# Rescheduling the routing, norm-statistics and ranking work among the slots of the attention pipeline's step

A Trainium2 kernel in raw Bass, reviewed for correctness before it was run.

## The reference

~~~python
import numpy as np
import jax
import jax.numpy as jnp
def _softmax(x, axis=-1):
    return jax.nn.softmax(x, axis=axis)
def _gelu(x):
    return jax.nn.gelu(x, approximate=True)
def _silu(x):
    return jax.nn.silu(x)
def _sigmoid(x):
    return jax.nn.sigmoid(x)
def _layernorm(x, axis=-1, eps=1e-05):
    m = jnp.mean(x, axis=axis, keepdims=True)
    v = jnp.var(x, axis=axis, keepdims=True)
    return (x - m) / jnp.sqrt(v + eps)
def _scatter_add(tgt, idx, src, axis=0):
    return tgt.at[idx].add(src)
def _segment_sum(src, seg, n):
    return jax.ops.segment_sum(src, seg, n)
kernel_name = 'mk_lm_tower_d1_tok_ids768_r4_4f48ef'
def setup_inputs(seed: int=0):
    np.random.seed(seed)
    _w = jnp.asarray
    def _rec_inputs():
        import jax
        import jax.numpy as jnp
        _rk = jax.random.key(seed)
        x = jax.random.randint(jax.random.fold_in(_rk, 1), (8, 512), 0, 25426, jnp.int32)
        fside_BS_values = jax.random.uniform(jax.random.fold_in(_rk, 21), (8, 512), jnp.float32, 0.0, 0.999927)
        return (x, fside_BS_values)
    x, fside_BS_values = _rec_inputs()
    def _L0_tok_setup():
        import jax, jax.numpy as jnp
        import numpy as np
        V, H, S, B = (25426, 192, 512, 8)
        DK = 64
        NUM_K = 4
        def _ln(x, g, b, eps):
            m = jnp.mean(x, axis=-1, keepdims=True)
            v = jnp.mean(jnp.square(x - m), axis=-1, keepdims=True)
            return (x - m) * jax.lax.rsqrt(v + eps) * g + b
        def _qgelu(x):
            return x * jax.nn.sigmoid(1.702 * x)
        key = jax.random.key(seed)
        ks = list(jax.random.split(key, 32))
        def nrm(k, shape, scale=0.02):
            return jax.random.normal(k, shape, dtype=jnp.float32) * scale
        inp = {}
        inp['input_ids'] = jax.random.randint(ks[0], (B, S), 0, V, dtype=jnp.int32)
        inp['values'] = jax.random.uniform(ks[1], (B, S), dtype=jnp.float32)
        inp['word_emb'] = nrm(ks[2], (V, H))
        inp['tok_type_emb'] = nrm(ks[3], (2, H))
        inp['pos_emb'] = nrm(ks[4], (S, H))
        names = ['promoter', 'co_exp', 'gene_family', 'peca_grn']
        for i, n in enumerate(names):
            inp[n + '_k'] = nrm(ks[5 + 3 * i], (V, DK), 1.0)
            inp[n + '_W'] = nrm(ks[6 + 3 * i], (DK, H))
            inp[n + '_b'] = jnp.zeros((H,), jnp.float32)
        cat_in = H * (1 + NUM_K) + 1
        inp['cat_fc_W'] = nrm(ks[20], (cat_in, H))
        inp['cat_fc_b'] = jnp.zeros((H,), jnp.float32)
        inp['cat_ln_g'] = jnp.ones((H,), jnp.float32)
        inp['cat_ln_b'] = jnp.zeros((H,), jnp.float32)
        inp['cat_proj_W'] = nrm(ks[21], (H, H))
        inp['cat_proj_b'] = jnp.zeros((H,), jnp.float32)
        inp['ln_g'] = jnp.ones((H,), jnp.float32)
        inp['ln_b'] = jnp.zeros((H,), jnp.float32)
        inp['homologous_index'] = jax.random.permutation(ks[22], jnp.arange(V, dtype=jnp.int32))
        return inp
    _L0_tok_all = _L0_tok_setup()
    _L0_tok_in = {k: v for k, v in _L0_tok_all.items() if k in ('word_emb', 'tok_type_emb', 'pos_emb', 'promoter_k', 'promoter_W', 'promoter_b', 'co_exp_k', 'co_exp_W', 'co_exp_b', 'gene_family_k', 'gene_family_W', 'gene_family_b', 'peca_grn_k', 'peca_grn_W', 'peca_grn_b', 'cat_fc_W', 'cat_fc_b', 'cat_ln_g', 'cat_ln_b', 'cat_proj_W', 'cat_proj_b', 'ln_g', 'ln_b', 'homologous_index')}
    del _L0_tok_all
    def _L0_attn_setup():
        import jax, jax.numpy as jnp
        import numpy as np
        ALPHA = 0.35
        def _round_ln_pow2(x):
            y = jnp.floor(jnp.log2(x))
            up = x - 2.0 ** y > 2.0 ** (y + 1.0) - x
            return 2.0 ** (y + up.astype(x.dtype))
        key = jax.random.key(seed)
        k1, k2, k3, k4, k5 = jax.random.split(key, 5)
        B, N, C = (64, 197, 192)
        return {'x': jax.random.normal(k1, (B, N, C), dtype=jnp.float32), 'qkv_weight': jax.random.normal(k2, (3 * C, C), dtype=jnp.float32) * 0.02, 'qkv_bias': jax.random.normal(k3, (3 * C,), dtype=jnp.float32) * 0.02, 'proj_weight': jax.random.normal(k4, (C, C), dtype=jnp.float32) * 0.02, 'proj_bias': jax.random.normal(k5, (C,), dtype=jnp.float32) * 0.02}
    _L0_attn_all = _L0_attn_setup()
    _L0_attn_in = {k: v for k, v in _L0_attn_all.items() if k in ('qkv_weight', 'qkv_bias', 'proj_weight', 'proj_bias')}
    del _L0_attn_all
    def _L0_ffn_setup():
        import jax, jax.numpy as jnp
        import numpy as np
        D_MODEL, D_FF, N_EXPERTS, TOP_K = (192, 768, 8, 2)
        B, S = (2, 256)
        LN_EPS = 1e-05
        def _layernorm(x, gamma, beta):
            mu = jnp.mean(x, axis=-1, keepdims=True)
            var = jnp.mean(jnp.square(x - mu), axis=-1, keepdims=True)
            return (x - mu) * jax.lax.rsqrt(var + LN_EPS) * gamma + beta
        key = jax.random.key(seed)
        k1, k2, k3, k4 = jax.random.split(key, 4)
        return {'hidden_states': jax.random.normal(k1, (B, S, D_MODEL), dtype=jnp.float32), 'ln_gamma': jnp.ones((D_MODEL,), dtype=jnp.float32), 'ln_beta': jnp.zeros((D_MODEL,), dtype=jnp.float32), 'router_w': jax.random.normal(k2, (D_MODEL, N_EXPERTS), dtype=jnp.float32) * 0.02, 'w1': jax.random.normal(k3, (N_EXPERTS, D_MODEL, D_FF), dtype=jnp.float32) * 0.02, 'w2': jax.random.normal(k4, (N_EXPERTS, D_FF, D_MODEL), dtype=jnp.float32) * 0.02}
    _L0_ffn_all = _L0_ffn_setup()
    _L0_ffn_in = {k: v for k, v in _L0_ffn_all.items() if k in ('ln_gamma', 'ln_beta', 'router_w', 'w1', 'w2')}
    del _L0_ffn_all
    return {'x': x, 'fside_BS_values': fside_BS_values, 'L0_tok_word_emb': _L0_tok_in['word_emb'], 'L0_tok_tok_type_emb': _L0_tok_in['tok_type_emb'], 'L0_tok_pos_emb': _L0_tok_in['pos_emb'], 'L0_tok_promoter_k': _L0_tok_in['promoter_k'], 'L0_tok_promoter_W': _L0_tok_in['promoter_W'], 'L0_tok_promoter_b': _L0_tok_in['promoter_b'], 'L0_tok_co_exp_k': _L0_tok_in['co_exp_k'], 'L0_tok_co_exp_W': _L0_tok_in['co_exp_W'], 'L0_tok_co_exp_b': _L0_tok_in['co_exp_b'], 'L0_tok_gene_family_k': _L0_tok_in['gene_family_k'], 'L0_tok_gene_family_W': _L0_tok_in['gene_family_W'], 'L0_tok_gene_family_b': _L0_tok_in['gene_family_b'], 'L0_tok_peca_grn_k': _L0_tok_in['peca_grn_k'], 'L0_tok_peca_grn_W': _L0_tok_in['peca_grn_W'], 'L0_tok_peca_grn_b': _L0_tok_in['peca_grn_b'], 'L0_tok_cat_fc_W': _L0_tok_in['cat_fc_W'], 'L0_tok_cat_fc_b': _L0_tok_in['cat_fc_b'], 'L0_tok_cat_ln_g': _L0_tok_in['cat_ln_g'], 'L0_tok_cat_ln_b': _L0_tok_in['cat_ln_b'], 'L0_tok_cat_proj_W': _L0_tok_in['cat_proj_W'], 'L0_tok_cat_proj_b': _L0_tok_in['cat_proj_b'], 'L0_tok_ln_g': _L0_tok_in['ln_g'], 'L0_tok_ln_b': _L0_tok_in['ln_b'], 'L0_tok_homologous_index': _L0_tok_in['homologous_index'], 'L0_attn_qkv_weight': _L0_attn_in['qkv_weight'], 'L0_attn_qkv_bias': _L0_attn_in['qkv_bias'], 'L0_attn_proj_weight': _L0_attn_in['proj_weight'], 'L0_attn_proj_bias': _L0_attn_in['proj_bias'], 'L0_ffn_ln_gamma': _L0_ffn_in['ln_gamma'], 'L0_ffn_ln_beta': _L0_ffn_in['ln_beta'], 'L0_ffn_router_w': _L0_ffn_in['router_w'], 'L0_ffn_w1': _L0_ffn_in['w1'], 'L0_ffn_w2': _L0_ffn_in['w2']}
def reference(x, fside_BS_values, L0_tok_word_emb, L0_tok_tok_type_emb, L0_tok_pos_emb, L0_tok_promoter_k, L0_tok_promoter_W, L0_tok_promoter_b, L0_tok_co_exp_k, L0_tok_co_exp_W, L0_tok_co_exp_b, L0_tok_gene_family_k, L0_tok_gene_family_W, L0_tok_gene_family_b, L0_tok_peca_grn_k, L0_tok_peca_grn_W, L0_tok_peca_grn_b, L0_tok_cat_fc_W, L0_tok_cat_fc_b, L0_tok_cat_ln_g, L0_tok_cat_ln_b, L0_tok_cat_proj_W, L0_tok_cat_proj_b, L0_tok_ln_g, L0_tok_ln_b, L0_tok_homologous_index, L0_attn_qkv_weight, L0_attn_qkv_bias, L0_attn_proj_weight, L0_attn_proj_bias, L0_ffn_ln_gamma, L0_ffn_ln_beta, L0_ffn_router_w, L0_ffn_w1, L0_ffn_w2):
    import jax
    import jax.numpy as jnp
    def _L0_tok_ref(input_ids, values, word_emb, tok_type_emb, pos_emb, promoter_k, promoter_W, promoter_b, co_exp_k, co_exp_W, co_exp_b, gene_family_k, gene_family_W, gene_family_b, peca_grn_k, peca_grn_W, peca_grn_b, cat_fc_W, cat_fc_b, cat_ln_g, cat_ln_b, cat_proj_W, cat_proj_b, ln_g, ln_b, homologous_index):
        import jax, jax.numpy as jnp
        import numpy as np
        V, H, S, B = (25426, 192, 512, 8)
        DK = 64
        NUM_K = 4
        def _ln(x, g, b, eps):
            m = jnp.mean(x, axis=-1, keepdims=True)
            v = jnp.mean(jnp.square(x - m), axis=-1, keepdims=True)
            return (x - m) * jax.lax.rsqrt(v + eps) * g + b
        def _qgelu(x):
            return x * jax.nn.sigmoid(1.702 * x)
        emb_warmup_alpha = 1.0
        seq_len = input_ids.shape[1]
        we = word_emb[input_ids]
        v = values[..., None].astype(jnp.float32)
        ids_shifted = homologous_index[input_ids]
        parts = [we, v]
        for tab, W, b in ((promoter_k, promoter_W, promoter_b), (co_exp_k, co_exp_W, co_exp_b), (gene_family_k, gene_family_W, gene_family_b), (peca_grn_k, peca_grn_W, peca_grn_b)):
            e = jnp.einsum('bsd,dh->bsh', tab[ids_shifted], W) + b
            parts.append(emb_warmup_alpha * e)
        x = jnp.concatenate(parts, axis=-1)
        h = jnp.einsum('bsc,ch->bsh', x, cat_fc_W) + cat_fc_b
        h = _ln(h, cat_ln_g, cat_ln_b, 1e-05)
        h = _qgelu(h)
        h = jnp.einsum('bsh,hk->bsk', h, cat_proj_W) + cat_proj_b
        emb = h + tok_type_emb[0] + pos_emb[:seq_len]
        emb = _ln(emb, ln_g, ln_b, 1e-12)
        return emb
    def _L0_attn_ref(x, qkv_weight, qkv_bias, proj_weight, proj_bias):
        import jax, jax.numpy as jnp
        import numpy as np
        ALPHA = 0.35
        def _round_ln_pow2(x):
            y = jnp.floor(jnp.log2(x))
            up = x - 2.0 ** y > 2.0 ** (y + 1.0) - x
            return 2.0 ** (y + up.astype(x.dtype))
        B, N, C = x.shape
        num_heads = 12
        head_dim = C // num_heads
        scale = head_dim ** (-0.5)
        global_max_x = jnp.abs(x).max(axis=(0, 1))
        max_weight = jnp.abs(qkv_weight).max(axis=0)
        channel_scale = _round_ln_pow2(global_max_x ** ALPHA / max_weight ** (1.0 - ALPHA))
        x_smoothed = x / channel_scale[None, None, :]
        weight_smoothed = qkv_weight * channel_scale[None, :]
        h = jnp.einsum('bnc,mc->bnm', x_smoothed, weight_smoothed) + qkv_bias
        qkv = h.reshape(B, N, 3, num_heads, head_dim).transpose(2, 0, 3, 1, 4)
        q, k, v = (qkv[0], qkv[1], qkv[2])
        attn = jnp.einsum('bhnd,bhmd->bhnm', q, k) * scale
        attn = jax.nn.softmax(attn, axis=-1)
        out = jnp.einsum('bhnm,bhmd->bhnd', attn, v)
        out = out.transpose(0, 2, 1, 3).reshape(B, N, C)
        out = jnp.einsum('bnc,mc->bnm', out, proj_weight) + proj_bias
        return out
    def _L0_ffn_ref(hidden_states, ln_gamma, ln_beta, router_w, w1, w2):
        import jax, jax.numpy as jnp
        import numpy as np
        D_MODEL, D_FF, N_EXPERTS, TOP_K = (192, 768, 8, 2)
        B, S = (2, 256)
        LN_EPS = 1e-05
        def _layernorm(x, gamma, beta):
            mu = jnp.mean(x, axis=-1, keepdims=True)
            var = jnp.mean(jnp.square(x - mu), axis=-1, keepdims=True)
            return (x - mu) * jax.lax.rsqrt(var + LN_EPS) * gamma + beta
        Bz, Sz, D = hidden_states.shape
        residual = hidden_states
        x = _layernorm(hidden_states, ln_gamma, ln_beta)
        tokens = x.reshape(-1, D)
        T = tokens.shape[0]
        logits = tokens @ router_w
        probs = jax.nn.softmax(logits, axis=-1)
        topw, topi = jax.lax.top_k(probs, TOP_K)
        topw = topw / jnp.sum(topw, axis=-1, keepdims=True)
        gates = jnp.zeros((T, N_EXPERTS), dtype=tokens.dtype)
        gates = gates.at[jnp.arange(T)[:, None], topi].set(topw)
        h = jnp.einsum('td,edf->etf', tokens, w1)
        h = jax.nn.silu(h)
        y = jnp.einsum('etf,efd->etd', h, w2)
        out = jnp.einsum('te,etd->td', gates, y)
        return residual + out.reshape(Bz, Sz, D)
    h = _L0_tok_ref(x, fside_BS_values, L0_tok_word_emb, L0_tok_tok_type_emb, L0_tok_pos_emb, L0_tok_promoter_k, L0_tok_promoter_W, L0_tok_promoter_b, L0_tok_co_exp_k, L0_tok_co_exp_W, L0_tok_co_exp_b, L0_tok_gene_family_k, L0_tok_gene_family_W, L0_tok_gene_family_b, L0_tok_peca_grn_k, L0_tok_peca_grn_W, L0_tok_peca_grn_b, L0_tok_cat_fc_W, L0_tok_cat_fc_b, L0_tok_cat_ln_g, L0_tok_cat_ln_b, L0_tok_cat_proj_W, L0_tok_cat_proj_b, L0_tok_ln_g, L0_tok_ln_b, L0_tok_homologous_index)
    h = h + _L0_attn_ref(_layernorm(h, axis=-1), L0_attn_qkv_weight, L0_attn_qkv_bias, L0_attn_proj_weight, L0_attn_proj_bias)
    h = h + _L0_ffn_ref(_layernorm(h, axis=-1), L0_ffn_ln_gamma, L0_ffn_ln_beta, L0_ffn_router_w, L0_ffn_w1, L0_ffn_w2)
    return h
_drawn_inputs = setup_inputs
def setup_inputs(seed=0):
    import zlib
    import numpy as np
    out = dict(_drawn_inputs(seed))
    spreads = {'L0_tok_promoter_b': (0.0, 0.1),
     'L0_tok_co_exp_b': (0.0, 0.1),
     'L0_tok_gene_family_b': (0.0, 0.1),
     'L0_tok_peca_grn_b': (0.0, 0.1),
     'L0_tok_cat_fc_b': (0.0, 0.1),
     'L0_tok_cat_ln_g': (1.0, 0.2),
     'L0_tok_cat_ln_b': (0.0, 0.1),
     'L0_tok_cat_proj_b': (0.0, 0.1),
     'L0_tok_ln_g': (1.0, 0.2),
     'L0_tok_ln_b': (0.0, 0.1),
     'L0_ffn_ln_gamma': (1.0, 0.6),
     'L0_ffn_ln_beta': (0.0, 2.0)}
    factors = {'L0_attn_qkv_bias': 8.0, 'L0_attn_proj_bias': 3.078}
    for name, (base, spread) in spreads.items():
        noise = np.random.default_rng([zlib.crc32(name.encode()), seed]).standard_normal(out[name].shape)
        drawn = base * np.exp(spread * noise) if base else spread * noise
        out[name] = jnp.asarray(drawn.astype(out[name].dtype))
    for name, factor in factors.items():
        out[name] = (out[name] * factor).astype(out[name].dtype)
    return out
~~~

## The kernel before

This version passed the check below.

Parts that the change does not touch are left out, as marked.

~~~python
from contextlib import ExitStack
import concourse.bass as bass
from concourse import mybir
F32 = mybir.dt.float32
BF16 = mybir.dt.bfloat16
I32 = mybir.dt.int32
ALU = mybir.AluOpType
ACT = mybir.ActivationFunctionType
AX = mybir.AxisListType
ds = bass.ds
P = 128
NB, S = 8, 512
TPB = S // P
NT = NB * TPB
H = 192
HC = H // 2
DK, NTAB = 64, 4
NH, HD = 12, 16
HG = 4
NG = NH // HG
E, FF = 8, 768
FC = FF // P
FH = FF // 2
CAP = NB * S
DU = 8
DT = 2 * NB * S // P + E
QP = 6
QPARTS = (0, 0, 1, 0, 2, 1)
KPARTS = (0, 1, 0, 2, 0, 1)
QROWS = QP * HD
NEG = 2
ROUTING = 2600
ALPHA = 0.35
SCALE = HD ** -0.5
FUSED = ((64, 0, 1), (0, 1, 2), (64, 2, 2), (0, 3, 3))
C_ID, C_TRI, C_ONE, C_LOW, C_CAP, C_F, C_PAD, C_TOK = 0, 128, 256, 384, 448, 456, 528, 529
C_PADTOK = C_TOK + NT
C_END = C_PADTOK + 1
# ... lines 39 to 50 left out
def build_program(nc, a, out_ext):
    ctx = ExitStack()
    with ctx:
        def sb(name, shape, dt=F32):
            return ctx.enter_context(nc.sbuf_tensor(name, shape, dt))
        def sem(name):
            return ctx.enter_context(nc.semaphore(name))
        qkd = nc.dram_tensor("qk_parts", [2, 3, P, 3, S], BF16, kind="Internal").ap()
        lists = nc.dram_tensor("expert_lists", [E * CAP + P, 2], F32, kind="Internal").ap()
        xrows = nc.dram_tensor("expert_input_rows", [NB * S + P, H], F32, kind="Internal").ap()
# ... lines 61 to 80 left out
        KS = part(2 * NH * S // 2).bitcast(BF16).rearrange("p (b h s) -> p b h s", b=2, h=NH)
        QS = part(2 * NH * S // 2).bitcast(BF16).rearrange("p (b h s) -> p b h s", b=2, h=NH)
        PT = part(2 * HG * S).rearrange("p (b h s) -> p b h s", b=2, h=HG)
        VV = part(2 * TPB * NH * 32).rearrange("p (b t h d) -> p b t h d", b=2, t=TPB, h=NH)
        xs = part(2 * 2 * S).rearrange("p (b k s) -> p b k s", b=2, k=2)
        at = NH * S
        G = part(4 * 512).rearrange("p (b n) -> p b n", b=4)
        GT = part(2 * 512).rearrange("p (b n) -> p b n", b=2)
# ... lines 89 to 105 left out
        OT = sb("OT", [P, 2, NG, S])
# ... lines 107 to 121 left out
        ps = ctx.enter_context(nc.psum_tensor("ps", [P, 8, 512], F32))
# ... lines 123 to 206 left out
        def a_pe(e):
# ... lines 208 to 220 left out
            def step(i, k):
# ... lines 222 to 237 left out
                if t := tile_of(i, k, 1):
# ... lines 239 to 241 left out
                    for c in range(4):
                        K = P if c < 3 else 66
# ... lines 244 to 476 left out
        R = 23
        R_DIF, R_SEL, R_SLOT = 2, 14, 17
# ... lines 479 to 489 left out
        XG = parts[:, :, :, :].rearrange("p b j s -> p (b j s)").bitcast(F32).rearrange("p (b n) -> p b n", b=DU)
# ... lines 491 to 493 left out
        Y = sums[:, 0:2 * H].rearrange("p (b n) -> p b n", b=2)
# ... lines 495 to 510 left out
        SB = 3
        S1, S2, PVB, MISC = 0, SB, 6, 7
        NS = TPB * HG
# ... lines 514 to 535 left out
        def upto(n, most):
            return max(0, min(n, most)) if isinstance(n, int) else n
        def qk_job(e, i, kb, b, m, free):
            e.wait_ge(xs_ready, 2 * b + 2)
# ... lines 540 to 553 left out
        def b_pe(e):
# ... lines 555 to 569 left out
                e.wait_ge(exp_done, NS * n + HG * kt + HG)
                if kt == 0:
                    after(e, pvs_ready, n)
                for h in range(HG):
                    mm = e.matmul(ps[32 * h:32 * h + 32, PVB, :], VV[:, kb, kt, HG * g + h, :], PT[:, kt % 2, h, :],
                                  start=kt == 0, stop=kt == TPB - 1)
                mm.then_inc(pv_done, 1)
            def turn(rt, hf):
                _, p, b = rt
                e.wait_ge(xff_ready, 2 * b + hf + 1)
                for t in range(2):
                    for kt in range(2):
                        m = e.transpose(ps[0:HC, MISC, P * (2 * t + kt):P * (2 * t + kt) + P],
                                        xf[:, p, 2 * hf + t, HC * kt:HC * kt + HC], ident)
                m.then_inc(xt4_done, 1)
            def logits(rt):
                e.wait_ge(xt4_ready, 2 * rt[2] + 2)
                for t in range(TPB):
                    for kt in range(2):
                        m = e.matmul(ps[:, MISC, E * t:E * t + E], xfT[0:HC, t, kt, :], wr[:, kt, :], start=kt == 0, stop=kt == 1)
                m.then_inc(lg_done, 1)
            def ranks(rt):
                _, p, b = rt
                one = const[:, C_ONE:C_ONE + P]
                e.wait_ge(route, R * b + R_SEL)
                e.matmul(ps[:, MISC, 0:TPB * E], const[:, C_TRI:C_TRI + P],
                         sel[:, p, :, :].rearrange("p t n -> p (t n)"), start=True, stop=False)
                for t in range(1, TPB):
                    e.matmul(ps[:, MISC, E * t:TPB * E], one,
                             sel[:, p, 0:TPB - t, :].rearrange("p t n -> p (t n)"), start=False, stop=False)
                e.matmul(ps[:, MISC, 0:TPB * E], one, cum[:, p, :].unsqueeze(1).broadcast_to((P, TPB, E)),
                         start=False, stop=True).then_inc(rank_done, 1)
            def step(i, kb):
                b = 2 * i + kb - 1
                nxt, att, prv = (batch_of(i, kb, lag) for lag in range(3))
                rt = batch_of(i, kb, 4)
                had = lambda lag: upto(b + 1 - lag, NB)
                pending = [(qk_copied, 6 * had(0)), (v_ready, 2 * had(0)), (nmt_ready, upto(3 * b - 1, NB * NG)),
                           (h2_ready, 2 * had(2))]
                if isinstance(i, int):
                    pending += [(xt4_ready, 2 * had(4)), (route, R * (had(4) - 1) + R_SLOT)]
                else:
                    pending = [(h2_ready, 2 * had(2))]
                def free():
                    for which, n in pending:
                        after(e, which, n)
                def job(which, n):
                    pending[:] = [(which, n)]
                for g in range(3):
                    cur, neg, old, last = (group_of(i, 3 * kb + g, lag) for lag in (3, 4, 5, 6))
                    if att and g == 0:
                        e.wait_ge(stack_in[att[1]], 192 * (att[0] + 1))
                    if att and g == 2:
                        e.wait_ge(v_ready, 2 * att[2] + 2)
                    if old:
                        e.wait_ge(neg_in[old[1] % 2], 32 * (3 * old[0] + old[1] // 2 + 1))
                    for k in range(8):
                        if cur:
                            p1(cur[2], cur[1], 2 * k)
                        if old:
                            p2(old[2], old[1], 2 * k)
                        if cur:
                            p1(cur[2], cur[1], 2 * k + 1)
                        if old:
                            p2(old[2], old[1], 2 * k + 1)
                        if k == 1 and last:
                            pv(last[2], last[1], 3)
                        if k in (3, 5, 7) and old:
                            pv(old[2], old[1], k // 2 - 1)
                        if k == 2 and neg:
                            ng, nm = neg[2], neg[1]
                            e.wait_ge(np_ready, ng + 1)
                            free()
                            for t in range(TPB):
                                mm = e.transpose(ps[0:2 * HG, MISC, 0:S // 2].bitcast(BF16)[:, P * t:P * t + P],
                                                 npt[:, nm % 2, t, :], identb[:, :])
                            mm.then_inc(nt_done, 1)
                            job(nmt_ready, ng + 1)
                        if rt and g == 0 and k in (1, 3):
                            free()
                            turn(rt, k // 2)
                            job(xt4_ready, 2 * rt[2] + k // 2 + 1)
                        if nxt:
                            if g == 0 and k in (4, 5, 6):
                                qk_job(e, *nxt, k - 4, free)
                                job(qk_copied, 6 * nxt[2] + 2 * (k - 3))
                            if g == 2 and k in (3, 4):
                                v_job(e, *nxt, k - 3, free)
                                job(v_ready, 2 * nxt[2] + k - 2)
                        if rt and g == 0 and k == 7:
                            free()
                            logits(rt)
                            job(route, R * rt[2] + R_DIF)
                        if rt and g == 2 and k == 0:
                            free()
                            ranks(rt)
                            job(route, R * rt[2] + R_SLOT)
                        if prv and g == 2 and k in (5, 7):
                            jj = (k - 5) // 2
                            pi, pk, pb = prv
                            e.wait_ge(ot_ready, 3 * pb + 3)
                            free()
                            for t in range(2):
                                sl = slice(P * (2 * jj + t), P * (2 * jj + t) + P)
                                for gg in range(NG):
                                    mm = e.matmul(ps[:, MISC, H * t:H * t + H], OT[:, pk, gg, sl], wo[:, gg, :],
                                                  start=gg == 0, stop=gg == NG - 1)
                            mm.then_inc(op_done[pk], 1)
                            job(h2_ready, 2 * pb + jj + 1)
            b_steps(e, step)
            e.wait_ge(route, R * NB)
            e.matmul(ps[:, PVB, 0:E], const[:, C_ONE:C_ONE + P], cum[:, NB % 2, :], start=True, stop=True).then_inc(cnt_done, 1)
        def qk_evac(e, m, i, kb):
            x = 6 * i + 3 * kb + m
            p = (3 * kb + m) % 2
            e.wait_ge(qk_done, x + 1)
            after(e, parts_ready, x - 1)
            e.activation(qk32[:, p, :], ps[:, MISC, :], ACT.Copy).then_inc(qk_copied, 1)
            if isinstance(x, int):
                if x >= 2:
                    e.wait_ge(stored[(m - 2) % 3], 16 * ((x - 2) // 3 + 1))
            else:
                e.wait_ge(stored[(m - 2) % 3], 16 * (2 * i + kb + (m - 2) // 3 + 1))
            e.activation(parts[:, p, 0, :], ps[:, MISC, :], ACT.Copy).then_inc(qk_copied, 1)
        def v_evac(e, jj, kb, x, used):
            e.wait_ge(v_done, x + 1)
            after(e, pv_done, used)
            e.activation(VV[:, kb, 2 * jj:2 * jj + 2, :, 0:HD],
                         ps[:, MISC, 0:2 * H].rearrange("p (t h d) -> p t h d", t=2, h=NH), ACT.Copy).then_inc(v_ready, 1)
        def b_act(e):
            smoothing_act(e)
            def norm(n, b):
                e.wait_ge(mv4_ready[n], TPB * b + TPB)
                e.activation(lv4[:, n, :], mv4[:, n, :, 1], ACT.Ln, bias=eps[:, 0:1]).then_inc(log4[n], 1)
                e.wait_ge(log4[n], b + 1)
                e.activation(rs4[:, n, :], lv4[:, n, :], ACT.Exp, scale=-0.5).then_inc(rs4_ready[n], 1)
            def route_act(g, k, i, kb, nm, rt):
                if rt and g == 0 and k in (1, 3):
                    hf = k // 2
                    e.wait_ge(xt4_done, 2 * rt[2] + hf + 1)
                    after(e, lg_done, rt[2])
                    e.activation(xfT[0:HC, 2 * hf:2 * hf + 2, :, :],
                                 ps[0:HC, MISC, :].rearrange("p (t k n) -> p t k n", t=2, k=2), ACT.Copy).then_inc(xt4_ready, 1)
                if nm and g == 0 and k == 7:
                    norm(0, nm[2])
                if nm and g == 1 and k in (0, 1):
                    b = nm[2]
                    e.wait_ge(aff_ready[0], 2 * b + 2)
                    after(e, xhat_ready, TPB * b)
                    gate(e)
                    for t in range(2 * k, 2 * k + 2):
                        e.activation(hs[:, t, :], hall[:, ds(TPB * b + t, 1), :].rearrange("p a n -> p (a n)"),
                                     ACT.Identity, bias=nmr[:, 0, t:t + 1], scale=rs4[:, 0, t:t + 1]).then_inc(hs_ready, 1)
                if rt and g == 1 and k == 1:
                    e.wait_ge(route, R * rt[2] + R_DIF)
                    e.activation(probs[:, :, :], dif[:, :, :], ACT.Exp).then_inc(rexp, 1)
                if nm and g == 1 and k in (6, 7):
                    b = nm[2]
                    e.wait_ge(hs_ready, TPB * b + TPB)
                    gate(e)
                    for t in range(2 * (k - 6), 2 * (k - 6) + 2):
                        x = hall[:, ds(TPB * b + t, 1), :].rearrange("p a n -> p (a n)")
                        e.activation(x, x, ACT.Identity, bias=nmr[:, 0, t:t + 1], scale=rp1[:, t:t + 1]).then_inc(res_ready, 1)
                if nm and g == 2 and k == 1:
                    norm(1, nm[2])
                if nm and g == 2 and k in (6, 7):
                    ni, p, b = nm
                    e.wait_ge(aff_ready[1], b + 1)
                    after(e, x_out[p], 16 * ni)
                    after(e, xt4_done, 2 * (b - 1))
                    for t in range(2 * (k - 6), 2 * (k - 6) + 2):
                        e.activation(xf[:, p, t, :], hs[:, t, :], ACT.Identity, bias=nmr[:, 1, t:t + 1],
                                     scale=rs4[:, 1, t:t + 1]).then_inc(xhat_ready, 1)
            def step(i, kb):
                nxt, nm, rt = batch_of(i, kb, 0), batch_of(i, kb, 3), batch_of(i, kb, 4)
                for g in range(3):
                    neg, old, last = (group_of(i, 3 * kb + g, lag) for lag in (4, 5, 6))
                    for k in range(8):
                        if old:
                            n, m = old[2], old[1]
                            for x in (2 * k, 2 * k + 1):
                                kt, h = x // HG, x % HG
                                e.wait_ge(p2_done, NS * n + x + 1)
                                if h == 0:
                                    after(e, pv_done, 4 * n + kt - 1)
                                e.activation(PT[:, kt % 2, h, :], ps[:, S2 + (NS * m + x) % SB, :],
                                             ACT.Exp, scale=SCALE).then_inc(exp_done, 1)
                        if k == 1 and last:
                            e.wait_ge(pv_done, 4 * last[2] + 4)
                            after(e, ot_ready, last[2])
                            e.activation(pvs[:, :], ps[:, PVB, :], ACT.Copy).then_inc(pvs_ready, 1)
                        if k == 2 and neg:
                            e.wait_ge(nt_done, neg[2] + 1)
                            after(e, neg_in[neg[1] % 2], 32 * (3 * neg[0] + neg[1] // 2))
                            e.activation(nmT[:, neg[1] % 2, :], ps[0:2 * HG, MISC, 0:S // 2].bitcast(BF16),
                                         ACT.Copy).then_inc(nmt_ready, 1)
                        if k == 3 and last:
                            if isinstance(i, int) and last[2] == 0:
                                e.wait_ge(c_pad, 64)
                            e.wait_ge(shf_done, last[2] + 1)
                            e.activation(sums[:, :], sums[:, :], ACT.Ln).then_inc(sum_log, 1)
                            e.wait_ge(sum_log, last[2] + 1)
                            e.activation(rsum[:, :], sums[:, :], ACT.Exp, scale=-1.0).then_inc(rsum_ready, 1)
                        if k == 3 and neg:
                            e.wait_ge(nmt_ready, neg[2] + 1)
                            nk, ng = neg[1] // 3, neg[1] % 3
                            for pt in range(NEG):
                                e.dma_start(QS[QROWS + pt:QROWS + pt + 1, nk, HG * ng:HG * ng + HG, :],
                                            nmT[HG * pt:HG * pt + HG, neg[1] % 2, :]).then_inc(neg_in[neg[1] % 2], 16)
                        if nxt:
                            if g == 0 and k in (4, 5, 6):
                                qk_evac(e, k - 4, nxt[0], nxt[1])
                            if g == 2 and k in (3, 4):
                                v_evac(e, k - 3, nxt[1], 2 * nxt[2] + k - 3, 4 * NG * (nxt[2] - 1))
                        route_act(g, k, i, kb, nm, rt)
            b_steps(e, step)
        def split(e, i, kb, m):
            x = 6 * i + 3 * kb + m
            p = (3 * kb + m) % 2
            e.wait_ge(qk_copied, 2 * x + 2)
            after(e, parts_ready, x)
            e.tensor_tensor(rest[:, :], qk32[:, p, :], parts[:, p, 0, :], ALU.subtract).then_inc(rest_done, 1)
            e.wait_ge(rest_done, x + 1)
            gate(e)
            e.tensor_copy(parts[:, p, 1, :], rest[:, :]).then_inc(mid_done, 1)
            e.wait_ge(mid_done, x + 1)
            e.tensor_tensor(parts[:, p, 2, :], rest[:, :], parts[:, p, 1, :], ALU.subtract).then_inc(parts_ready, 1)
        def b_pool(e):
            e.memset(VV[:, :, :, :, HD:32], 1.0).then_inc(b_fill, 1)
            e.wait_ge(b_fill, 1)
            e.memset(KS[QROWS:QROWS + NEG, :, :, :], 1.0).then_inc(b_fill, 1)
            e.wait_ge(b_fill, 2)
            e.memset(xs[HC:HC + 1, :, 1, :], 1.0).then_inc(b_fill, 1)
            e.wait_ge(b_fill, 3)
            e.memset(zero, 0.0).then_inc(c_zero, 1)
            e.wait_ge(c_zero, 1)
            e.memset(pad_entry[:, 0:1], 0.0).then_inc(c_zero, 1)
            e.wait_ge(c_zero, 2)
            e.tensor_copy(pad_entry[:, 1:2], const[:, C_PADTOK:C_PADTOK + 1]).then_inc(c_zero, 1)
            def gamma_beta(p, b, hf):
                x = xf[:, p, 2 * hf:2 * hf + 2, :]
                c = c5[:, :, :]
                e.wait_ge(xhat_ready, TPB * b + 2 * hf + 2)
                after(e, xff_ready, 2 * b + hf)
                e.tensor_tensor(c, x, lnp[:, 4, :].unsqueeze(1).broadcast_to((P, 2, H)), ALU.mult).then_inc(c5_done, 1)
                e.wait_ge(c5_done, 2 * b + hf + 1)
                e.tensor_tensor(x, c, lnp[:, 5, :].unsqueeze(1).broadcast_to((P, 2, H)), ALU.add).then_inc(xff_ready, 1)
            def before_it(b):
                e.wait_ge(route, R * b + 7)
                low = const[:, C_LOW:C_LOW + E * E].unsqueeze(1).broadcast_to((P, TPB, E * E))
                eqt = equal.rearrange("p (t e) -> p t e", t=TPB)
                e.tensor_tensor(eqt, eqt, low, ALU.mult).then_inc(route, 1)
                e.wait_ge(route, R * b + 8)
                e.tensor_tensor(above, above, equal, ALU.add).then_inc(route, 1)
            def step(i, kb):
                nxt, nm, rt = batch_of(i, kb, 0), batch_of(i, kb, 3), batch_of(i, kb, 4)
                if nxt and not (isinstance(i, int) and nxt[2] == 0):
                    for m in range(3):
                        split(e, nxt[0], nxt[1], m)
                if rt:
                    before_it(rt[2])
                if nm:
                    gamma_beta(nm[1], nm[2], 0)
                    gamma_beta(nm[1], nm[2], 1)
                if rt:
                    e.wait_ge(slots_ready, rt[2] + 1)
# ... lines 836 to 843 left out
        def b_sync(e):
# ... lines 845 to 868 left out
            def step(i, kb):
                nxt, nm, rt = batch_of(i, kb, 0), batch_of(i, kb, 3), batch_of(i, kb, 4)
                if rt:
                    b = rt[2]
                    e.wait_ge(xff_ready, 2 * b + 2)
                    e.dma_start(xrows[ds(S * b, S), :].rearrange("(t p) c -> p t c", p=P), xf[:, rt[1], :, :]).then_inc(x_out[rt[1]], 16)
                if nxt:
                    stacks(nxt[0], nxt[1])
                if nm:
                    b = nm[2]
                    e.wait_ge(res_ready, TPB * b + TPB)
                    e.dma_start(out_ext[ds(S * b, S), :].rearrange("(t p) c -> p t c", p=P),
                                hall[:, ds(TPB * b, TPB), :]).then_inc(res_out, 16)
            b_steps(e, step)
        def b_dve(e):
# ... lines 884 to 888 left out
            def sums4(n, b, hf):
                for t in (2 * hf, 2 * hf + 1):
                    if n == 0:
                        gate(e)
                        e.bn_stats(st4[:, 0, t, :], hall[:, ds(TPB * b + t, 1), :].rearrange("p a n -> p (a n)")).then_inc(bn4[0], 1)
                    else:
                        e.wait_ge(hs_ready, TPB * b + TPB)
                        gate(e)
# ... lines 897 to 903 left out
            def offsets(n, b):
# ... lines 905 to 907 left out
                if n == 0:
                    e.tensor_scalar(rp1, rs4[:, 0, :], 1.0, None, ALU.add).then_inc(aff_ready[0], 1)
                e.scalar_tensor_tensor(nmr[:, n, :], mv4[:, n, :, 0], -1.0, rs4[:, n, :], ALU.mult, ALU.mult).then_inc(aff_ready[n], 1)
            def choose(part, i, p, b):
                n = (0, 2, 5, 9)[part]
                def did(ins):
                    nonlocal n
                    n += 1
                    ins.then_inc(route, 1)
                def have(k):
                    e.wait_ge(route, R * b + k)
                if part == 0:
                    lg = ps[:, MISC, 0:TPB * E].rearrange("p (t n) -> p t n", t=TPB)
                    e.wait_ge(lg_done, b + 1)
                    did(e.tensor_reduce(mx, lg, AX.X, ALU.max))
                    have(1)
                    did(e.tensor_tensor(dif, lg, spread(mx), ALU.subtract))
                    return
                if part == 1:
                    e.wait_ge(rexp, b + 1)
                    did(e.tensor_reduce(sm, probs, AX.X, ALU.add))
                    have(3)
                    did(e.reciprocal(rs, sm))
                    have(4)
                    did(e.tensor_tensor(probs, probs, spread(rs), ALU.mult))
                    return
                ab = above.rearrange("p (t e f) -> p t e f", t=TPB, e=E)
                if part == 2:
                    q4 = probs.unsqueeze(2).broadcast_to((P, TPB, E, E))
                    p4 = probs.unsqueeze(3).broadcast_to((P, TPB, E, E))
                    eq = equal.rearrange("p (t e f) -> p t e f", t=TPB, e=E)
                    have(5)
                    did(e.tensor_tensor(eq, q4, p4, ALU.is_equal))
                    did(e.tensor_tensor(ab, q4, p4, ALU.is_gt))
                    return
                have(9)
                did(e.tensor_reduce(rk, ab, AX.X, ALU.add))
                have(10)
                did(e.tensor_scalar(sel[:, p, :, :], rk, 2.0, None, ALU.is_lt))
                did(e.tensor_scalar(first, rk, 0.0, None, ALU.is_equal))
                have(11)
                did(e.tensor_reduce(bsel, sel[:, p, :, :].rearrange("p t n -> p n t"), AX.X, ALU.add))
                did(e.tensor_scalar(second, rk, 1.0, None, ALU.is_equal))
                have(13)
                after(e, rank_done, b)
                did(e.tensor_tensor(cum[:, (p + 1) % 2, :], cum[:, p, :], bsel, ALU.add))
                assert n == 15
            def place(part, i, p, b):
                n = 15 if part == 0 else R
                def did(ins):
                    nonlocal n
                    n += 1
                    ins.then_inc(route, 1)
                def have(k):
                    e.wait_ge(route, R * b + k)
                if part == 0:
                    have(15)
                    did(e.tensor_tensor(tmp, first, probs, ALU.mult))
                    e.wait_ge(rank_done, b + 1)
                    did(e.tensor_tensor(slot, ps[:, MISC, 0:TPB * E].rearrange("p (t n) -> p t n", t=TPB),
                                        const[:, C_CAP:C_CAP + E].unsqueeze(1).broadcast_to((P, TPB, E)), ALU.add))
                    did(e.tensor_tensor(tmp2, second, probs, ALU.mult))
                    have(16)
                    did(e.tensor_reduce(pa, tmp, AX.X, ALU.add))
                    have(18)
                    did(e.tensor_reduce(pb_, tmp2, AX.X, ALU.add))
                    did(e.tensor_tensor(first, first, slot, ALU.mult))
                    have(20)
                    did(e.tensor_tensor(dn, pa, pb_, ALU.add))
                    did(e.tensor_tensor(second, second, slot, ALU.mult))
                    assert n == R
                    return
                have(22)
                e.reciprocal(rd, dn).then_inc(slot_sum, 1)
                e.tensor_reduce(sa, first, AX.X, ALU.add).then_inc(slot_sum, 1)
                have(R)
                e.tensor_reduce(sb_, second, AX.X, ALU.add).then_inc(slot_sum, 1)
                e.wait_ge(slot_sum, 3 * b + 3)
                after(e, scat[p], 128 * i)
                for x, pr_ in enumerate((pa, pb_)):
                    e.tensor_tensor(entry[:, p, :, x, 0], pr_, rd, ALU.mult).then_inc(gates_in, 1)
                    e.tensor_copy(entry[:, p, :, x, 1], const[:, ds(C_TOK + TPB * b, TPB)]).then_inc(gates_in, 1)
                e.tensor_copy(slots[:, p, :, 0], sa).then_inc(gates_in, 1)
                e.wait_ge(gates_in, 5 * b + 5)
                e.tensor_copy(slots[:, p, :, 1], sb_).then_inc(slots_ready, 1)
            def route_dve(g, k, nm, rt):
                if nm and g == 1 and k == 0:
                    offsets(0, nm[2])
                if rt:
                    if (g, k) in ((1, 0), (1, 1), (1, 3), (1, 5)):
                        choose((k + 1) // 2, *rt)
                    if g == 2 and k in (1, 3):
                        place(k // 2, *rt)
                if nm:
                    b = nm[2]
                    if g == 0 and k in (3, 5):
                        e.wait_ge(h2_ready, 2 * b + k // 4 + 1)
                        sums4(0, b, k // 4)
                    if g == 0 and k == 6:
                        mean_var4(0, b)
                    if g == 1 and k in (6, 7):
                        sums4(1, b, k - 6)
                    if g == 2 and k == 0:
                        mean_var4(1, b)
                    if g == 2 and k == 5:
                        offsets(1, b)
            def x_in(i, kb, b, kt):
                if kt == 0:
                    after(e, qk_done, 3 * (b - 1))
                    after(e, v_done, 2 * (b - 1))
                e.tensor_scalar(xs[0:HC, kb, kt, :], xT[0:HC, ds(b, 1), kt, :].rearrange("p a n -> p (a n)"),
                                ics[:, kt:kt + 1], None, ALU.mult).then_inc(xs_ready, 1)
            def step(i, kb):
                nxt, prv, nm, rt = (batch_of(i, kb, lag) for lag in (0, 2, 3, 4))
                if isinstance(i, int) and i == 0 and kb == 0:
                    x_in(*nxt, 0)
                    x_in(*nxt, 1)
                    for m in range(3):
                        split(e, 0, 0, m)
                    nxt = None
                for g in range(3):
                    cur, neg, last = (group_of(i, 3 * kb + g, lag) for lag in (3, 4, 6))
                    for k in range(8):
                        if cur:
                            n, m = cur[2], cur[1]
                            if k == 0:
                                after(e, nt_done, n - 1)
                            for uu in range(2):
                                x = NS * n + 2 * k + uu
                                e.wait_ge(p1_done, x + 1)
                                e.tensor_reduce(nmx[:, m % 2, 2 * (k % 2) + uu, k // 2:k // 2 + 1], ps[:, S1 + (NS * m + 2 * k + uu) % SB, :],
                                                AX.X, ALU.max, negate=True).then_inc(max_done, 1)
                        if k == 0 and neg:
                            n, m = neg[2], neg[1]
                            e.wait_ge(max_done, NS * n + NS)
                            e.tensor_copy(npt[:, m % 2, :, 0:HG], nmx[:, m % 2, :, :]).then_inc(nh_done, 1)
                            e.wait_ge(nh_done, n + 1)
                            e.tensor_tensor(npt[:, m % 2, :, HG:2 * HG], nmx[:, m % 2, :, :], npt[:, m % 2, :, 0:HG],
                                            ALU.subtract).then_inc(np_ready, 1)
                        route_dve(g, k, nm, rt)
                        if nxt and g == 0 and k in (1, 2):
                            x_in(*nxt, k - 1)
                        if k == 2 and last:
                            n = last[2]
                            e.wait_ge(pvs_ready, n + 1)
                            gate(e)
                            e.stream_shuffle(sums[:, :], pvs[:, :], [HD] * 32).then_inc(shf_done, 1)
                        if k == 4 and last:
                            n, m = last[2], last[1]
                            lk, lg = m // 3, m % 3
                            e.wait_ge(rsum_ready, n + 1)
                            after(e, op_done[lk], 2 * last[0])
                            e.tensor_tensor(OT[:, lk, lg, :], pvs[:, :], rsum[:, :], ALU.mult).then_inc(ot_ready, 1)
                        if prv and g == 2 and k in (6, 7):
                            jj = k - 6
                            e.wait_ge(op_done[prv[1]], 2 * prv[0] + jj + 1)
                            hh = hall[:, ds(4 * prv[2] + 2 * jj, 2), :].rearrange("p a n -> p (a n)")
                            e.tensor_tensor(hh, ps[:, MISC, 0:2 * H], hh, ALU.add).then_inc(h2_ready, 1)
            b_steps(e, step)
        def c_begin(e):
            e.wait_ge(h2_ready, 2 * NB)
        def c_sync(e):
            c_begin(e)
            for x in range(E):
                e.dma_start(w1[0:HC, x, :, :], a["w1"][:, x, :, :]).then_inc(s_w, 16)
                e.dma_start(w2[:, x, :, :], a["w2"][:, x, :, :]).then_inc(s_w, 16)
        def make_plan(e):
            n = 0
            def did(ins):
                nonlocal n
                n += 1
                ins.then_inc(plan, 1)
                e.wait_ge(plan, n)
            e.wait_ge(cnt_done, 1)
            did(e.tensor_copy(cnt, ps[:, PVB, 0:E]))
            did(e.tensor_copy(nti, cnt))
            did(e.tensor_scalar(nti, nti, P - 1, None, ALU.add))
            did(e.tensor_scalar(nti, nti, P.bit_length() - 1, None, ALU.arith_shift_right))
            did(e.tensor_copy(ntl, nti))
            did(e.tensor_scalar(ntl, ntl, float(P), None, ALU.mult))
            pair = above[:, 0:E * E].rearrange("p (e f) -> p e f", e=E)
            did(e.tensor_tensor(pair, ntl.unsqueeze(1).broadcast_to((P, E, E)),
                                const[:, C_LOW:C_LOW + E * E].rearrange("p (e f) -> p e f", e=E), ALU.mult))
            did(e.tensor_reduce(start, pair, AX.X, ALU.add))
            did(e.tensor_tensor(stop_, start, cnt, ALU.add))
            did(e.tensor_tensor(shift, const[:, C_CAP:C_CAP + E], start, ALU.subtract))
            did(e.tensor_scalar(shift, shift, const[:, C_PAD:C_PAD + 1], None, ALU.subtract))
            f = const[:, C_F:C_F + DT].unsqueeze(2).broadcast_to((P, DT, E))
            def per_expert(x):
                return x.unsqueeze(1).broadcast_to((P, DT, E))
            e.tensor_tensor(behind, f, per_expert(start), ALU.is_ge).then_inc(plan, 1)
            e.tensor_tensor(within, f, per_expert(stop_), ALU.is_lt).then_inc(plan, 1)
# ... lines 1100 to 1275 left out
def host_arrays(I):
    import numpy as np
    A = {k: np.asarray(v) for k, v in I.items()}
# ... lines 1279 to 1318 left out
def kernel(**inputs):
# ... lines 1320 to 1324 left out
    aps = {n[3:]: nc.dram_tensor(n, v.shape, mybir.dt.from_np(v.dtype), kind="ExternalInput").ap() for n, v in arrays.items()}
    out = nc.dram_tensor("out_0", [NB * S + P, H], F32, kind="ExternalOutput").ap()
# ... lines 1327 to 1330 left out
~~~

## The change

The change moves the router's small jobs to later slots of the pipelined step, so that each engine reaches a job when its inputs are already there. The logits matmul goes from slot (0,7) to (1,0), the top-2 selection is spread over (1,1) to (2,0), and the rank matmuls and slot placement go to the end of group 2. The second norm's statistics and its `Ln`/`Exp` pair also move by a few slots. The arithmetic and the semaphore totals per batch stay the same.

~~~diff
--- before.py
+++ after.py
@@ -655,13 +655,13 @@
                                 job(qk_copied, 6 * nxt[2] + 2 * (k - 3))
                             if g == 2 and k in (3, 4):
                                 v_job(e, *nxt, k - 3, free)
                                 job(v_ready, 2 * nxt[2] + k - 2)
-                        if rt and g == 0 and k == 7:
+                        if rt and g == 1 and k == 0:
                             free()
                             logits(rt)
                             job(route, R * rt[2] + R_DIF)
-                        if rt and g == 2 and k == 0:
+                        if rt and g == 2 and k == 6:
                             free()
                             ranks(rt)
                             job(route, R * rt[2] + R_SLOT)
                         if prv and g == 2 and k in (5, 7):
@@ -719,9 +719,9 @@
                     gate(e)
                     for t in range(2 * k, 2 * k + 2):
                         e.activation(hs[:, t, :], hall[:, ds(TPB * b + t, 1), :].rearrange("p a n -> p (a n)"),
                                      ACT.Identity, bias=nmr[:, 0, t:t + 1], scale=rs4[:, 0, t:t + 1]).then_inc(hs_ready, 1)
-                if rt and g == 1 and k == 1:
+                if rt and g == 1 and k == 2:
                     e.wait_ge(route, R * rt[2] + R_DIF)
                     e.activation(probs[:, :, :], dif[:, :, :], ACT.Exp).then_inc(rexp, 1)
                 if nm and g == 1 and k in (6, 7):
                     b = nm[2]
@@ -729,9 +729,9 @@
                     gate(e)
                     for t in range(2 * (k - 6), 2 * (k - 6) + 2):
                         x = hall[:, ds(TPB * b + t, 1), :].rearrange("p a n -> p (a n)")
                         e.activation(x, x, ACT.Identity, bias=nmr[:, 0, t:t + 1], scale=rp1[:, t:t + 1]).then_inc(res_ready, 1)
-                if nm and g == 2 and k == 1:
+                if nm and g == 2 and k == 4:
                     norm(1, nm[2])
                 if nm and g == 2 and k in (6, 7):
                     ni, p, b = nm
                     e.wait_ge(aff_ready[1], b + 1)
@@ -993,12 +993,12 @@
             def route_dve(g, k, nm, rt):
                 if nm and g == 1 and k == 0:
                     offsets(0, nm[2])
                 if rt:
-                    if (g, k) in ((1, 0), (1, 1), (1, 3), (1, 5)):
-                        choose((k + 1) // 2, *rt)
-                    if g == 2 and k in (1, 3):
-                        place(k // 2, *rt)
+                    if (g, k) in ((1, 1), (1, 3), (1, 5), (2, 0)):
+                        choose(k // 2 if g == 1 else 3, *rt)
+                    if g == 2 and k in (6, 7):
+                        place(k - 6, *rt)
                 if nm:
                     b = nm[2]
                     if g == 0 and k in (3, 5):
                         e.wait_ge(h2_ready, 2 * b + k // 4 + 1)
@@ -1006,9 +1006,9 @@
                     if g == 0 and k == 6:
                         mean_var4(0, b)
                     if g == 1 and k in (6, 7):
                         sums4(1, b, k - 6)
-                    if g == 2 and k == 0:
+                    if g == 2 and k == 1:
                         mean_var4(1, b)
                     if g == 2 and k == 5:
                         offsets(1, b)
             def x_in(i, kb, b, kt):
~~~

## The check

The check is the build for the chip, then a run in the instruction-level simulator with its race detector on. The run must end, and the outputs must be finite and agree with the reference within bounds. The ways it can end:

A. it passes
B. a data race: two accesses to the same memory (SBUF, PSUM or DRAM) that nothing orders, a PSUM bank conflict among them
C. a semaphore race: a wait that different increments can meet, or an increment or clear that is not ordered with a wait and can change what the wait sees
D. deadlock or hang: instructions wait on each other for ever, whether the build finds the cycle, the simulator stops, or the run times out
E. NaN or inf turns up in an output or on the way
F. wrong values: finite, but they differ from the reference by more than the check allows
G. a read of memory that was never written or still holds another tile's data, or an access out of bounds
H. the build refuses the kernel: no space, an operand or instruction that the hardware rules do not allow, or a check of the builder such as low-precision accumulation
I. the chip stops the program with an error

## The review, before the run

The shared resource is PSUM bank `MISC`. The PE uses it for turns, negated-max transposes, qk, v, logits, ranks and the output projection. Each new use first calls `free()`, which waits for the reader recorded by the last `job(...)`. The Trainium skill's page "PSUM — Partial Sum Buffer" makes this handover necessary, because two engines in one bank and quadrant collide. It also says the VectorE queue is strict FIFO, so program order on DVE counts as much as the semaphores.

**New order of MISC uses on the PE.**
- Group 0: turn, neg, turn, qk ×3.
- Group 1: logits at k=0, neg at k=2.
- Group 2: neg at k=2, v at k=3 and 4, projection half 0 at k=5, ranks at k=6, projection half 1 at k=7.

Ranks now sits between the two projection halves.

**Ranks against projection (least trust).** After half 0 the PE records `job(h2_ready, 2 * pb + jj + 1)` with jj=0, that is `2*pb+1`. At (2,6) it calls `free()` before `ranks(rt)`, so it waits for `h2_ready >= 2*pb+1`. The only visible increment of `h2_ready` is DVE's `e.tensor_tensor(hh, ps[:, MISC, 0:2 * H], hh, ALU.add)`. For half 0 that instruction is issued at g=2, k=6.

In the DVE body of that same slot, `route_dve(g, k, nm, rt)` stands above the `if prv and g == 2 and k in (6, 7)` block. `route_dve` now runs `place(0, ...)` at (2,6). It does one multiply, then `e.wait_ge(rank_done, b + 1)`. `rank_done` comes only from the last matmul of `ranks`, behind the PE's `free()`.

With numbers: `prv` has lag 2 and `rt` lag 4, so both first exist in the fifth step, s = 2i+kb = 4, with pb=2 and rt batch 0.
- DVE has finished batches 0 and 1, so `h2_ready` is 4. The PE waits for 5.
- `rank_done` is 0. DVE waits for 1, and the add that would make `h2_ready` 5 is behind that wait.

Neither can move. ACT then stops for `p2_done` at (2,7), and Pool stops for `slots_ready`. Before the change, ranks and `place(0)` ran at (2,0) and (2,1), ahead of the projection, so this cycle could not form. The drain steps s=10 and 11 have no `prv` and would be free of it, but s=4 comes first.

**Other moves, checked.**
- Logits at (1,0): `free()` waits for the last qk copy, done by ACT at (0,6). DVE takes `lg_done` at (1,1). The neg transpose at (1,2) waits for `R_DIF`=2, which DVE reaches at (1,1). Safe.
- `rexp`: ACT at (1,2) waits for route 2, after `nt_done`, which also needs only DVE's (1,1). DVE reads `probs` at (1,3). Safe.
- Part numbers: `k // 2` gives 0, 1, 2 for k=1, 3, 5, and (2,0) gives 3. `place(k - 6)` gives 0 and 1. The route count is still 2+3+(2 DVE+2 Pool)+6+8 = 23 = R.
- Pool's `before_it` waits for route 7, reached at (1,5). `choose` part 3 waits for 9 at (2,0). Pool gets there without anything later from DVE.
- `cum`: ranks reads `cum[:, p]` and part 3 writes `cum[:, (p+1)%2]` after `rank_done >= b`. Safe.
- Norm 1: `mean_var4(1)` at (2,1), `norm(1)` at (2,4), `offsets(1)` at (2,5). ACT's k=4 needs from the PE scores up to x=9, the `pv` block issued at k=3 and the v job. The PE supplies these without DVE's k=5 work. Safe.
- Step-start `pending`: with `prv` present the last job is still half 1, matching `(h2_ready, 2 * had(2))`. In the drain the `R_SLOT` entry covers ranks.
- Shapes, dtypes, initial writes and numerics are unchanged.

`after` and `batch_of` are not shown. Their uses fit only a wait for a positive count and a lagged batch index.

Chances: A 2%, B 1%, C 1%, D 94%, E 0%, F 1%, G 0%, H 1%, I 0%.

Forecast: D

## The result

The version deadlocked.

~~~text
DeadlockException: Deadlock detected!
simulate(): machine quiescent with 8 timeline(s) still parked — deadlock:
  core 0 I-10582: parked on SemWait { wait: SyncWait { sync_type: semaphore, id: 188, ant_name: Some("rank_done"), wait_mode: sem_ge_reg, wait_value: None, wait_reg: Some("DVE_tmp_10259") }, receive_overhead_ns: 7 }
  core 0 I-10583: parked on DeviceAcquire { device: Engine { engine: DVE, component: WAIT_STAGE }, role: OTHER, parts: DeviceParts { mask: 65535, mode: 0 } }
  core 0 I-10585: parked on DeviceAcquire { device: Engine { engine: DVE, component: WAIT_STAGE }, role: OTHER, parts: DeviceParts { mask: 65535, mode: 0 } }
  core 0 I-3569: parked on SemWait { wait: SyncWait { sync_type: semaphore, id: 230, ant_name: Some("h2_ready"), wait_mode: sem_ge_reg, wait_value: None, wait_reg: Some("PE_tmp_3565") }, receive_overhead_ns: 12 }
  core 0 I-441: parked on SemWait { wait: SyncWait { sync_type: semaphore, id: 182, ant_name: Some("xff_ready"), wait_mode: sem_ge_reg, wait_value: None, wait_reg: Some("SP_tmp_438") }, receive_overhead_ns: 0 }
  core 0 I-7493: parked on SemWait { wait: SyncWait { sync_type: semaphore, id: 222, ant_name: Some("p2_done"), wait_mode: sem_ge_reg, wait_value: None, wait_reg: Some("Activation_tmp_7490") }, receive_overhead_ns: 8 }
  core 0 I-7495: parked on DeviceAcquire { device: Engine { engine: Activation, component: WAIT_STAGE }, role: OTHER, parts: DeviceParts { mask: 65535, mode: 0 } }
  core 0 I-994: parked on SemWait { wait: SyncWait { sync_type: semaphore, id: 180, ant_name: Some("xhat_ready"), wait_mode: sem_ge_reg, wait_value: None, wait_reg: Some("Pool_tmp_991") }, receive_overhead_ns: 8 }
  Core 0: PE waits for DVE, DVE waits for PE.
  The program has branches, so an instruction said to be still to come may never run.
  Core 0: PE is stuck at I-3569 (RegisterAlu, just before kernel.py:595): h2_ready (Sem230) is 4 and must be >= 5. DVE I-10601 (TensorTensor, kernel.py:1065) would add 1, but comes 12 instructions after I-10582, where DVE is stuck; 7 more instructions would add to it.
  Core 0: DVE is stuck at I-10582 (TensorTensor, kernel.py:967): rank_done (Sem188) is 0 and must be >= 1. PE I-3575 (Matmult, kernel.py:600) would add 1, but comes 5 instructions after I-3569, where PE is stuck; 5 more instructions would add to it.
  Core 0: SP is stuck at I-441 (DMACopy, kernel.py:874): xff_ready (Sem182) is 3 and must be >= 4. PL I-990 (TensorTensor, kernel.py:816) adds 1 on each pass of its loop, and PL is stuck in that loop at I-994; 9 more instructions would add to it.
[cut]
~~~

## The repair

A later version passed the same check. Against the failing version:

~~~diff
--- before.py
+++ after.py
@@ -1038,37 +1038,37 @@
                                 e.tensor_reduce(nmx[:, m % 2, 2 * (k % 2) + uu, k // 2:k // 2 + 1], ps[:, S1 + (NS * m + 2 * k + uu) % SB, :],
                                                 AX.X, ALU.max, negate=True).then_inc(max_done, 1)
                         if k == 0 and neg:
                             n, m = neg[2], neg[1]
                             e.wait_ge(max_done, NS * n + NS)
                             e.tensor_copy(npt[:, m % 2, :, 0:HG], nmx[:, m % 2, :, :]).then_inc(nh_done, 1)
                             e.wait_ge(nh_done, n + 1)
                             e.tensor_tensor(npt[:, m % 2, :, HG:2 * HG], nmx[:, m % 2, :, :], npt[:, m % 2, :, 0:HG],
                                             ALU.subtract).then_inc(np_ready, 1)
+                        if prv and g == 2 and k in (6, 7):
+                            jj = k - 6
+                            e.wait_ge(op_done[prv[1]], 2 * prv[0] + jj + 1)
+                            hh = hall[:, ds(4 * prv[2] + 2 * jj, 2), :].rearrange("p a n -> p (a n)")
+                            e.tensor_tensor(hh, ps[:, MISC, 0:2 * H], hh, ALU.add).then_inc(h2_ready, 1)
                         route_dve(g, k, nm, rt)
                         if nxt and g == 0 and k in (1, 2):
                             x_in(*nxt, k - 1)
                         if k == 2 and last:
                             n = last[2]
                             e.wait_ge(pvs_ready, n + 1)
                             gate(e)
                             e.stream_shuffle(sums[:, :], pvs[:, :], [HD] * 32).then_inc(shf_done, 1)
                         if k == 4 and last:
                             n, m = last[2], last[1]
                             lk, lg = m // 3, m % 3
                             e.wait_ge(rsum_ready, n + 1)
                             after(e, op_done[lk], 2 * last[0])
                             e.tensor_tensor(OT[:, lk, lg, :], pvs[:, :], rsum[:, :], ALU.mult).then_inc(ot_ready, 1)
-                        if prv and g == 2 and k in (6, 7):
-                            jj = k - 6
-                            e.wait_ge(op_done[prv[1]], 2 * prv[0] + jj + 1)
-                            hh = hall[:, ds(4 * prv[2] + 2 * jj, 2), :].rearrange("p a n -> p (a n)")
-                            e.tensor_tensor(hh, ps[:, MISC, 0:2 * H], hh, ALU.add).then_inc(h2_ready, 1)
             b_steps(e, step)
         def c_begin(e):
             e.wait_ge(h2_ready, 2 * NB)
         def c_sync(e):
             c_begin(e)
             for x in range(E):
                 e.dma_start(w1[0:HC, x, :, :], a["w1"][:, x, :, :]).then_inc(s_w, 16)
                 e.dma_start(w2[:, x, :, :], a["w2"][:, x, :, :]).then_inc(s_w, 16)
         def make_plan(e):
~~~

## Which parts matter

Each of these was run through the same check:

- only the part of the repair at lines 1047 to 1047 (from `route_dve(g, k, nm, rt)`) of the failing version: failed with a data race ("RaceCondition: Single-core race (core 0) / READ(hall) without proper synchronization with prior op WRITE(hall) which is DVE instruction #596, but this READ is only synchronized with DVE instructions through #592. / Prior Instruction I-9988 : DVE TensorTensor wait:S[out_proj_done0]>=1 out=[dt.float32@hall_set:[[6144, 128], [1, 384]]] in=[dt.float32@ps_set+3584:[[4096, 128], [1, 384]], dt.float32@hall_set:[[6144, 128], [1, 384]]] op=AluOpType.add  update:S[h2_ready]++1")
- only the part of the repair at lines 1061 to 1065 (from `if prv and g == 2 and k in (6, 7):`) of the failing version: deadlocked, as before

## Why

**The fault.** The fault is the order of two blocks in one slot of DVE, set against the order of two jobs on the PE. Both concern PSUM bank `MISC`.

PE code order in group 2, after the change:
- At k=5 the first projection half writes `MISC` and records `job(h2_ready, 2 * pb + jj + 1)` with jj=0.
- At k=6, `if rt and g == 2 and k == 6:` calls `free()`, which waits for that `h2_ready` value. `ranks(rt)` follows, and its last matmul increments `rank_done`.

DVE code order in slot (2,6) of the failing version:
- `route_dve(g, k, nm, rt)` comes first. Through `place(k - 6, *rt)` it runs `place(0)`, which issues one multiply and then `e.wait_ge(rank_done, b + 1)`.
- The block `if prv and g == 2 and k in (6, 7):` comes after it. Its add ends in `.then_inc(h2_ready, 1)`.

So DVE waits for `rank_done`, which the PE would raise after its own wait. The PE waits for `h2_ready`, which DVE would raise after its own wait.

**The numbers.** `prv` has lag 2 and `rt` lag 4. They first meet in step 2i+kb = 4, with pb=2 and rt batch 0. Batches 0 and 1 have given `h2_ready` 4 increments, and the PE needs 2·2+1 = 5. `rank_done` is 0 and DVE needs 1. The tool prints exactly these: "h2_ready (Sem230) is 4 and must be >= 5" and "rank_done (Sem188) is 0 and must be >= 1". It places the missing add 12 instructions after DVE's wait.

**The other parked engines follow from this.**
- ACT waits for `p2_done`, whose next score blocks sit behind the PE's wait.
- Pool waits for `xhat_ready` in `gamma_beta`. `xff_ready` is 3, so batch 1's first half is done. The second half needs xhat 8, which ACT issues at (2,7) after its `p2_done` wait.
- SP waits for `xff_ready` 4, which is 2·1+2 for batch 1.

**The repair.** The `prv` block moves above `route_dve`. At k=6 DVE now adds half 0 first. The block's one wait is on `op_done`, from the PE's k=5. `h2_ready` reaches 5, the PE issues ranks, and `place(0)` proceeds to `R_SLOT`. That frees `MISC` for half 1 at k=7, and the half-1 add comes before `place(1)`. The drain order on DVE now matches the fill order on the PE, so this cures the cycle. No wait was weakened or removed. The repair leaves all the new slots as they are. Those of logits, `rexp`, `norm(1)`, `mean_var4(1)` and `choose` add no wait to the cycle.

**The runs of parts.** Neither half isolates the cause, because the two are one move.
- Insertion alone (line 1047) leaves both copies, so each half is added twice. It failed with a data race on `hall`. The prior writer waits for `S[out_proj_done0]>=1` and writes `hall` with no printed offset. That fits batch 0, half 0, in step 2, before step 4, so this run does not test the deadlock. The second copy, which reads `hall` under the same `op_done` wait, is the likely reader, but the printed text does not name it.
- Deletion alone (lines 1061 to 1065) removes the only `h2_ready` increment visible. It deadlocked, and the code accounts for that through the missing increments. Its full message is not printed.

A different repair, moving `place(0)` later than the add in the same slot, is the same ordering by other means; not run.

## On a chip

The program would hang on a chip as well. PE and DVE each run their own instruction stream, with matmuls and VectorE instructions in program order, and synchronize only through semaphores; the Trainium skill's page "Debugging Trainium Hangs" lists an unsatisfiable set of semaphore waits as a cause of kernel hangs. No chip run is shown.

## The review in hindsight

The review was right. The deciding step was reading the order inside one DVE slot: "`route_dve(g, k, nm, rt)` stands above the `if prv and g == 2 and k in (6, 7)` block". It set that against the PE's `free()` before `ranks`. The values it predicted for step 4, `h2_ready` 4 against 5 and `rank_done` 0 against 1, are those the tool printed; the tool does not print the step.

One side remark was wrong. It said "Pool stops for `slots_ready`", but Pool stopped earlier, at `xhat_ready`. In Pool's `step`, the second `gamma_beta` call stands before the wait for `slots_ready`. It needs `xhat_ready` from ACT's slot (2,7), which lies behind ACT's `p2_done` wait. The review had already placed ACT's stop there, so the code would have shown this. It does not touch the cause or the forecast.

## What to carry to other kernels

When a job moves to a slot between two other users of a shared PSUM bank, list the fills on the producing engine and the drains on the consuming engine in code order, down to the order of blocks within one slot. If the drains do not come in the same order as the fills, each engine can wait for an increment that sits behind the other's wait. Check this in the first step where both pipeline stages are active, since earlier steps may run clean.
